# A change to a kernel

A Trainium2 kernel in Tile. Each change is traced through the code before it is run; then its result is given, and at the end why.

## The reference

~~~python
import numpy as np
import jax
import jax.numpy as jnp
def _softmax(x, axis=-1):
    return jax.nn.softmax(x, axis=axis)
def _gelu(x):
    return jax.nn.gelu(x, approximate=True)
def _silu(x):
    return jax.nn.silu(x)
def _sigmoid(x):
    return jax.nn.sigmoid(x)
def _layernorm(x, axis=-1, eps=1e-05):
    m = jnp.mean(x, axis=axis, keepdims=True)
    v = jnp.var(x, axis=axis, keepdims=True)
    return (x - m) / jnp.sqrt(v + eps)
def _scatter_add(tgt, idx, src, axis=0):
    return tgt.at[idx].add(src)
def _segment_sum(src, seg, n):
    return jax.ops.segment_sum(src, seg, n)
kernel_name = 'mk_adaln_ffn_d1_seqx_r2_4aee00'
def setup_inputs(seed: int=0):
    np.random.seed(seed)
    _w = jnp.asarray
    def _rec_inputs():
        import jax
        import jax.numpy as jnp
        _rk = jax.random.key(seed)
        x = -0.000125 + 0.9999 * jax.random.normal(jax.random.fold_in(_rk, 1), (4, 1024, 1024), jnp.float32)
        _lenS = 1024 - jax.random.randint(jax.random.fold_in(_rk, 7), (4,), 0, max(1, 1024 // 4) + 1, jnp.int32)
        _lenS2 = 1024 - jax.random.randint(jax.random.fold_in(_rk, 8), (4,), 0, max(1, 1024 // 4) + 1, jnp.int32)
        fside_BxSxS_0 = -1.52775e-05 + 0.999936 * jax.random.normal(jax.random.fold_in(_rk, 11), (4, 1024, 1024), jnp.float32)
        cond_512 = -5.03954e-05 + 1.00559 * jax.random.normal(jax.random.fold_in(_rk, 12), (4, 256), jnp.float32)
        return (x, fside_BxSxS_0, cond_512)
    x, fside_BxSxS_0, cond_512 = _rec_inputs()
    def _L0_cond_setup():
        import jax, jax.numpy as jnp
        from jax import lax
        import numpy as np
        B, T, C, TD = (8, 1024, 1024, 256)
        def _bi_wkv(r, k, v, w, u, time_emb):
            tf = jax.nn.sigmoid(jnp.sum(time_emb, axis=-1))[:, None, None]
            decay = jnp.exp(-jnp.exp(w.astype(jnp.float32)))[None, :] * (0.5 + 0.5 * tf[:, :, 0])
            kf = k.astype(jnp.float32)
            vf = v.astype(jnp.float32)
            ek = jnp.exp(jnp.minimum(kf, 30.0))
            ekv = ek * vf
            def step(carry, x):
                a, b = carry
                ekv_t, ek_t = x
                a = a * decay + ekv_t
                b = b * decay + ek_t
                return ((a, b), (a, b))
            ekv_t = jnp.swapaxes(ekv, 0, 1)
            ek_t = jnp.swapaxes(ek, 0, 1)
            init = (jnp.zeros_like(decay), jnp.zeros_like(decay))
            _, (nf, df) = lax.scan(step, init, (ekv_t, ek_t))
            _, (nb, db) = lax.scan(step, init, (ekv_t, ek_t), reverse=True)
            nf = jnp.swapaxes(nf, 0, 1)
            df = jnp.swapaxes(df, 0, 1)
            nb = jnp.swapaxes(nb, 0, 1)
            db = jnp.swapaxes(db, 0, 1)
            euk = jnp.exp(jnp.minimum(u.astype(jnp.float32)[None, None, :] + kf, 30.0))
            num = nf + nb - ekv + euk * vf
            den = df + db - ek + euk
            base = jax.nn.sigmoid(r.astype(jnp.float32)) * (num / jnp.maximum(den, 1e-08))
            out = base * (0.8 + 0.2 * tf)
            return out.astype(r.dtype)
        key = jax.random.key(seed)
        ks = jax.random.split(key, 6)
        return {'r': jax.random.normal(ks[0], (B, T, C), dtype=jnp.float32), 'k': jax.random.normal(ks[1], (B, T, C), dtype=jnp.float32), 'v': jax.random.normal(ks[2], (B, T, C), dtype=jnp.float32), 'w': jax.random.normal(ks[3], (C,), dtype=jnp.float32), 'u': jax.random.normal(ks[4], (C,), dtype=jnp.float32), 'time_emb': jax.random.normal(ks[5], (B, TD), dtype=jnp.float32)}
    _L0_cond_all = _L0_cond_setup()
    _L0_cond_in = {k: v for k, v in _L0_cond_all.items() if k in ('w', 'u')}
    del _L0_cond_all
    def _L0_ffn_setup():
        import jax, jax.numpy as jnp
        import numpy as np
        B, L, D = (4, 2048, 1024)
        DF = 4 * D
        CAPACITY_RATIO = 0.5
        key = jax.random.key(seed)
        ks = jax.random.split(key, 4)
        s = 0.02
        return {'x': jax.random.normal(ks[0], (B, L, D), dtype=jnp.float32), 'w_r': jax.random.normal(ks[1], (D,), dtype=jnp.float32) * s, 'b_r': jnp.zeros((), dtype=jnp.float32), 'w1': jax.random.normal(ks[2], (D, DF), dtype=jnp.float32) * s, 'b1': jnp.zeros((DF,), dtype=jnp.float32), 'w2': jax.random.normal(ks[3], (DF, D), dtype=jnp.float32) * s, 'b2': jnp.zeros((D,), dtype=jnp.float32)}
    _L0_ffn_all = _L0_ffn_setup()
    _L0_ffn_in = {k: v for k, v in _L0_ffn_all.items() if k in ('w_r', 'b_r', 'w1', 'b1', 'w2', 'b2')}
    del _L0_ffn_all
    return {'x': x, 'fside_BxSxS_0': fside_BxSxS_0, 'cond_512': cond_512, 'L0_cond_w': _L0_cond_in['w'], 'L0_cond_u': _L0_cond_in['u'], 'L0_ffn_w_r': _L0_ffn_in['w_r'], 'L0_ffn_b_r': _L0_ffn_in['b_r'], 'L0_ffn_w1': _L0_ffn_in['w1'], 'L0_ffn_b1': _L0_ffn_in['b1'], 'L0_ffn_w2': _L0_ffn_in['w2'], 'L0_ffn_b2': _L0_ffn_in['b2']}
def reference(x, fside_BxSxS_0, cond_512, L0_cond_w, L0_cond_u, L0_ffn_w_r, L0_ffn_b_r, L0_ffn_w1, L0_ffn_b1, L0_ffn_w2, L0_ffn_b2):
    import jax
    import jax.numpy as jnp
    def _L0_cond_ref(r, k, v, w, u, time_emb):
        import jax, jax.numpy as jnp
        from jax import lax
        import numpy as np
        B, T, C, TD = (8, 1024, 1024, 256)
        def _bi_wkv(r, k, v, w, u, time_emb):
            tf = jax.nn.sigmoid(jnp.sum(time_emb, axis=-1))[:, None, None]
            decay = jnp.exp(-jnp.exp(w.astype(jnp.float32)))[None, :] * (0.5 + 0.5 * tf[:, :, 0])
            kf = k.astype(jnp.float32)
            vf = v.astype(jnp.float32)
            ek = jnp.exp(jnp.minimum(kf, 30.0))
            ekv = ek * vf
            def step(carry, x):
                a, b = carry
                ekv_t, ek_t = x
                a = a * decay + ekv_t
                b = b * decay + ek_t
                return ((a, b), (a, b))
            ekv_t = jnp.swapaxes(ekv, 0, 1)
            ek_t = jnp.swapaxes(ek, 0, 1)
            init = (jnp.zeros_like(decay), jnp.zeros_like(decay))
            _, (nf, df) = lax.scan(step, init, (ekv_t, ek_t))
            _, (nb, db) = lax.scan(step, init, (ekv_t, ek_t), reverse=True)
            nf = jnp.swapaxes(nf, 0, 1)
            df = jnp.swapaxes(df, 0, 1)
            nb = jnp.swapaxes(nb, 0, 1)
            db = jnp.swapaxes(db, 0, 1)
            euk = jnp.exp(jnp.minimum(u.astype(jnp.float32)[None, None, :] + kf, 30.0))
            num = nf + nb - ekv + euk * vf
            den = df + db - ek + euk
            base = jax.nn.sigmoid(r.astype(jnp.float32)) * (num / jnp.maximum(den, 1e-08))
            out = base * (0.8 + 0.2 * tf)
            return out.astype(r.dtype)
        return _bi_wkv(r, k, v, w, u, time_emb)
    def _L0_ffn_ref(x, w_r, b_r, w1, b1, w2, b2):
        import jax, jax.numpy as jnp
        import numpy as np
        B, L, D = (4, 2048, 1024)
        DF = 4 * D
        CAPACITY_RATIO = 0.5
        b, l, d = x.shape
        k = int(l * CAPACITY_RATIO)
        scores = jnp.einsum('bld,d->bl', x, w_r) + b_r
        _, idx = jax.lax.top_k(scores, k)
        x_sel = jnp.take_along_axis(x, idx[:, :, None], axis=1)
        h = jax.nn.gelu(jnp.einsum('bkd,df->bkf', x_sel, w1) + b1)
        out_sel = jnp.einsum('bkf,fd->bkd', h, w2) + b2
        batch_ix = jnp.arange(b)[:, None]
        out = jnp.zeros_like(x).at[batch_ix, idx].set(out_sel)
        return out
    x = x + _L0_ffn_ref(_L0_cond_ref(x, fside_BxSxS_0, fside_BxSxS_0, L0_cond_w, L0_cond_u, cond_512), L0_ffn_w_r, L0_ffn_b_r, L0_ffn_w1, L0_ffn_b1, L0_ffn_w2, L0_ffn_b2)
    return x
_drawn_inputs = setup_inputs
def setup_inputs(seed=0):
    import zlib
    import numpy as np
    out = dict(_drawn_inputs(seed))
    spreads = {'L0_ffn_b1': (0.0, 0.1), 'L0_ffn_b2': (0.0, 0.1)}
    factors = {}
    for name, (base, spread) in spreads.items():
        noise = np.random.default_rng([zlib.crc32(name.encode()), seed]).standard_normal(out[name].shape)
        drawn = base * np.exp(spread * noise) if base else spread * noise
        out[name] = jnp.asarray(drawn.astype(out[name].dtype))
    for name, factor in factors.items():
        out[name] = (out[name] * factor).astype(out[name].dtype)
    return out
~~~

## The kernel

This version passes the check below. Parts that the changes do not touch are left out, as marked.

~~~python
from contextlib import ExitStack
from itertools import chain
import numpy as np
import concourse.bass as bass
import concourse.tile as tile
from concourse import bass_isa, mybir
from concourse.masks import make_identity
from concourse._compat import with_exitstack
F32 = mybir.dt.float32
F16 = mybir.dt.float16
BF16 = mybir.dt.bfloat16
I32 = mybir.dt.int32
AF = mybir.ActivationFunctionType
ALU = mybir.AluOpType
AX = mybir.AxisListType
PSUM = bass.MemoryType.PSUM
DRAM = bass.MemoryType.DRAM
B, T, C, F, TD = 4, 1024, 1024, 4096, 256
K = T // 2
P = 128
NT = T // P
NC = C // P
NF = F // P
NS = K // P
G = 2
FG = NF // G
FAST, FAST1 = 2, 3
SEVEN = (1, 2, 6, 7, 5, 4, 3)
NP = FG // 2
E30 = float(np.exp(np.float32(30.0)))
@with_exitstack
def adaln_ffn(ctx, tc, x, f, cond, cw, cu, w_r, b_r, w1, b1, w2, b2, out):
    nc = tc.nc
    V, A, PE, PL, SP = nc.vector, nc.scalar, nc.tensor, nc.gpsimd, nc.sync
    const = ctx.enter_context(tc.tile_pool(name="const", bufs=1))
    sm = ctx.enter_context(tc.tile_pool(name="sm", bufs=2))
    dram = ctx.enter_context(tc.tile_pool(name="dram", bufs=1, space=DRAM))
    wpool = ctx.enter_context(tc.tile_pool(name="wpool", bufs=4))
    early = ExitStack()
    rawp = early.enter_context(tc.tile_pool(name="rawp", bufs=3, side="right"))
    first = ExitStack()
    pp1 = first.enter_context(tc.tile_pool(name="pp1", bufs=1))
    pp2 = first.enter_context(tc.tile_pool(name="pp2", bufs=2))
    pq = first.enter_context(tc.tile_pool(name="pq", bufs=1, space=PSUM))
    x_rows = x.rearrange("b t c -> (b t) c")
    out_rows = out.rearrange("b t c -> (b t) c")
    yscr = [dram.tile([T, C], F32, name=f"yscr{b}") for b in range(B)]
    w1s = [dram.tile([P, 4096], F16, name=f"w1s{i}") for i in range(16)]
    w2s = [dram.tile([P, 4096], F16, name=f"w2s{i}") for i in range(16)]
    w1t = [dram.tile([P, 4096], F16, name=f"w1t{i}") for i in range(16)]
    w2t = [dram.tile([P, 4096], F16, name=f"w2t{i}") for i in range(16)]
    ident = const.tile([P, P], F32, name="ident")
    make_identity(nc, ident)
    ones = const.tile([P, P], F32, name="ones")
    PL.memset(ones, 1.0)
    iota = const.tile([P, K], F16, name="iota")
    PL.iota(iota, pattern=[[1, K]], base=0, channel_multiplier=0, allow_small_or_imprecise_dtypes=True)
    tok = const.tile([P, NT], F16, name="tok")
    PL.iota(tok, pattern=[[P, NT]], base=0, channel_multiplier=1, allow_small_or_imprecise_dtypes=True)
    after = const.tile([P, T], mybir.dt.int8, name="after")
# ... lines 61 to 64 left out
    behind = const.tile([P, NT], F32, name="behind")
    PL.iota(behind, pattern=[[-P, NT]], base=T - 1, channel_multiplier=-1, allow_small_or_imprecise_dtypes=True)
    one = const.tile([P, 1], F16, name="one")
    PL.memset(one, 1.0)
    ngd = const.tile([P, 2], F32, name="ngd")
    PL.memset(ngd[:, 0:1], -1e-8)
    PL.memset(ngd[:, 1:2], 1e-8)
    junk_a = const.tile([P, T], BF16, name="junk_a")
    junk_v = const.tile([P, K], BF16, name="junk_v")
    cols = const.tile([P, NF + 2 * NC], F32, name="cols")
# ... lines 75 to 77 left out
    small = pp1.tile([NF + 2 * NC, P], F32, name="small")
    cnd = pp1.tile([P, B * TD // P], F32, name="cnd")
    own = const.tile([P, B], F32, name="own")
    wr_b = const.tile([P, C], F32, name="wr_b")
    b2_b = const.tile([P, C], F32, name="b2_b")
    br_b = const.tile([P, 1], F32, name="br_b")
    def small_inputs():
        A.dma_start(out=small[0:NF, :], in_=b1.rearrange("(a p) -> a p", p=P))
        A.dma_start(out=small[NF : NF + NC, :], in_=cw.rearrange("(a p) -> a p", p=P))
        A.dma_start(out=small[NF + NC : NF + 2 * NC, :], in_=cu.rearrange("(a p) -> a p", p=P))
        A.dma_start(out=cnd, in_=cond.rearrange("b (q t) -> (b q) t", t=B * TD // P))
        PL.affine_select(own, ones[:, 0:B], pattern=[[-P // B, B]], compare_op=ALU.is_ge, fill=0.0, base=0, channel_multiplier=1)
        PL.affine_select(own, own, pattern=[[P // B, B]], compare_op=ALU.is_gt, fill=0.0, base=P // B, channel_multiplier=-1)
    def wide_inputs():
        SP.dma_start(out=wr_b, in_=w_r.rearrange("(o c) -> o c", o=1).to_broadcast([P, C]))
        SP.dma_start(out=br_b, in_=b_r.rearrange("(o c) -> o c", o=1).to_broadcast([P, 1]))
    def step(gen):
        return next(gen, "end") if gen is not None else "end"
    def pow2_scale(dst, src, name, room=0):
        t = sm.tile([P, 1], I32, name=f"pw_t{name}", tag="pw_t")
        e = sm.tile([P, 2], I32, name=f"pw_e{name}", tag="pw_e")
        V.tensor_scalar(t, src.bitcast(I32), 23, None, ALU.logical_shift_right)
        V.tensor_scalar(t, t, 1, None, ALU.add)
        V.tensor_scalar(t, t, 1, None, ALU.logical_shift_right)
        V.tensor_scalar(e[:, 0:1], t, -1, 205 - room, ALU.mult, ALU.add)
        V.tensor_scalar(e[:, 1:2], t, 49 + room, None, ALU.add)
        V.tensor_scalar(dst.bitcast(I32), e, 23, None, ALU.logical_shift_left)
    def sum_all(dst, src):
        r = sm.tile([P, 1], F32, name="sa_r")
        V.tensor_reduce(r, src, AX.X, ALU.add)
        ps = pm.tile([P, 1], F32, name="sa_ps", tag="pm")
        PE.matmul(ps, ones, r, start=True, stop=True)
        V.tensor_copy(dst, ps)
    dec = const.tile([P, B, NC], F32, name="dec")
    gain = const.tile([P, B, NC], F32, name="gain")
    start = const.tile([P, B, NC], F32, name="start")
    ngc = const.tile([P, B], F32, name="ngc")
    b1n = const.tile([P, 1], F32, name="b1n")
    sums = []
    def first_sums():
        r = sm.tile([P, 2], F32, name="sa_r2", bufs=1)
        for i, (_, src) in enumerate(sums):
            V.tensor_reduce(r[:, i : i + 1], src, AX.X, ALU.add)
        yield
        ps = pq.tile([P, 2], F32, name="sa_ps2", tag="kps0")
        PE.matmul(ps, ones, r, start=True, stop=True)
        for i, (dst, _) in enumerate(sums):
            V.tensor_copy(dst, ps[:, i : i + 1])
    def decays():
        psm = pq.tile([P, NF + 2 * NC], F32, name="psm", tag="num")
        PE.transpose(psm, small, ident[0 : NF + 2 * NC, 0 : NF + 2 * NC])
        V.tensor_copy(cols, psm)
        part = const.tile([P, 1], F32, name="part")
        V.tensor_reduce(part, cnd, AX.X, ALU.add)
        V.tensor_scalar(own, own, part, None, ALU.mult)
        dw = const.tile([P, NC], F32, name="dw")
# ... lines 134 to 136 left out
        csum = pq.tile([P, B], F32, name="csum", tag="den", bufs=2)
        PE.matmul(csum, ones, own, start=True, stop=True)
        tf = const.tile([P, B], F32, name="tf")
        A.activation(tf, csum, AF.Tanh, scale=0.5)
        dsc = const.tile([P, B], F32, name="dsc")
        V.tensor_scalar(dsc, tf, 0.25, 0.75, ALU.mult, ALU.add)
        for b in range(B):
            V.tensor_scalar(dec[:, b, :], dw, dsc[:, b : b + 1], None, ALU.mult)
            if b == 0:
                yield
        V.tensor_scalar(tf, tf, 0.5, 0.5, ALU.mult, ALU.add)
        V.tensor_scalar(ngc, tf, -0.1, -0.4, ALU.mult, ALU.add)
        b1s = sm.tile([P, 1], F32, name="b1s", bufs=1)
        A.activation(junk_a[:, 0:NF], b1c, AF.Square, accum_out=b1s)
        yield
        sums.append((b1n, b1s))
    def gains():
        d, c = dec.rearrange("p b n -> p (b n)"), gain.rearrange("p b n -> p (b n)")
        dn = sm.tile([P, B * NC], F32, name="dn", bufs=1)
        V.tensor_scalar(dn, d, 1.0, -1.0, ALU.subtract, ALU.mult)
        V.scalar_tensor_tensor(c, d, 1.0, dn, ALU.add, ALU.mult)
        V.tensor_scalar(c, c, 2.0**-40, None, ALU.max)
        V.reciprocal(dn, c)
        V.tensor_tensor(start.rearrange("p b n -> p (b n)"), d, dn, ALU.mult)
    w1r = w1.rearrange("(kc p) (i c) -> i p kc c", p=P, c=2 * P)
    w2r = w2.rearrange("(i a p) (h c) -> h i p a c", p=P, a=4, h=2)
    frob = [[const.tile([P, 1], F32, name=f"frob{k}{g}") for g in range(G)] for k in range(2)]
    wsc = [[const.tile([P, 2], F32, name=f"wsc{k}{g}") for g in range(G)] for k in range(2)]
    NCH = 16 // G
    def wload(k, i, name, q=SP, pool=None):
        raw = (pool or rawp).tile([P, 2048], F32, name=f"{name}{k}_{i}", tag="big" if pool else "raw")
        if k == 0:
            q.dma_start(out=raw.rearrange("p (a c) -> p a c", a=8), in_=w1r[i])
        else:
            q.dma_start(out=raw.rearrange("p (a c) -> p a c", a=4), in_=w2r[i % 2, i // 2])
        return raw
    def weight_stats(k, g):
        st = const.tile([P, NCH], F32, name=f"st{k}{g}")
# ... lines 175 to 186 left out
        pow2_scale(wsc[k][g], frob[k][g], f"w{k}{g}", room=1)
    def pin(ins):
        tc.keep_in_program_order(ins)
    state = [dict() for _ in range(B)]
    def cond_tile(b, ct):
        st = state[b]
        if ct == 0:
            st["scp"] = sm.tile([P, NT, NC], F32, name="scp")
            st["sqp"] = sm.tile([P, NC], F32, name="sqp")
# ... lines 196 to 199 left out
        def load():
            v["fk"] = cp2.tile([P, NT, P], F32, name="fk", tag="fk")
            SP.dma_start(out=v["fk"], in_=f[b].rearrange("(n p) c -> p n c", p=P)[:, :, cs])
            v["xs"] = cp2.tile([P, NT, P], F32, name="xs", bufs=3)
            SP.dma_start(out=v["xs"], in_=x[b].rearrange("(n p) c -> p n c", p=P)[:, :, cs])
        def s0():
            v["kps"] = kps = pc.tile([P, T], F32, name="kps", tag="pc")
            for n in range(NT):
                PE.transpose(kps[:, n * P : (n + 1) * P], v["fk"][:, n, :], ident)
        def exps():
            v["ek"] = cp1.tile([P, T], F32, name="ek")
            v["eu"] = cp1.tile([P, T], F32, name="eu")
            pin(A.activation(v["ek"], v["kps"], AF.Exp))
            pin(A.activation(v["eu"], v["kps"], AF.Exp, bias=uc[:, ct : ct + 1]))
        def s1():
            V.tensor_scalar(v["ek"], v["ek"], E30, gain[:, b, ct : ct + 1], ALU.min, ALU.mult)
            v["ekv"] = cp1.tile([P, T], F32, name="ekv")
            V.tensor_tensor(v["ekv"], v["ek"], v["kps"], ALU.mult)
            v["euv"] = cp1.tile([P, T], F32, name="euv")
            V.scalar_tensor_tensor(v["euv"], v["eu"], E30, v["kps"], ALU.min, ALU.mult)
            SP.dma_start(out=out[b].rearrange("(n p) c -> p n c", p=P)[:, :, cs], in_=v["xs"])
        def fore(to, src):
            v[to] = z = cp1.tile([P, T], F32, name=to)
            V.tensor_tensor_scan(z, db_, v[src], 0.0, ALU.mult, ALU.add)
            v["z" + to] = z0 = sm.tile([P, 1], F32, name="z0", bufs=4)
            V.tensor_scalar(z0, z[:, T - 1 : T], start[:, b, ct : ct + 1], None, ALU.mult)
        def back(to):
            z = v[to]
            V.tensor_tensor_scan(z[:, ::-1], db_, z[:, ::-1], v["z" + to], ALU.mult, ALU.add)
        def s2():
            fore("df", "ek")
            fore("nf", "ekv")
        def s3():
            back("nf")
        def s4():
            back("df")
            df = v["df"]
            V.scalar_tensor_tensor(df, v["eu"], E30, df, ALU.min, ALU.add)
        def relu():
            v["r0"] = r0 = cp1.tile([P, T], F32, name="r0")
            pin(A.activation(r0, v["df"], AF.Relu, bias=ngd[:, 0:1]))
        def ln():
            pin(A.activation(v["r0"], v["r0"], AF.Ln, bias=ngd[:, 1:2]))
        def recip():
            r0 = v["r0"]
            pin(A.activation(r0, r0, AF.Exp, scale=-1.0))
        def s4b():
            V.tensor_tensor(v["nf"], v["nf"], v["euv"], ALU.add)
        def s5():
            df, nf, r0 = v["df"], v["nf"], v["r0"]
            V.scalar_tensor_tensor(df, df, 1e-8, r0, ALU.max, ALU.mult)
            V.scalar_tensor_tensor(nf, nf, ngc[:, b : b + 1], r0, ALU.mult, ALU.mult)
            V.scalar_tensor_tensor(nf, df, 2.0, nf, ALU.subtract, ALU.mult)
        def s6():
            v["qps"] = qps = pc.tile([P, NT, P], F32, name="qps", tag="pc")
            for n in range(NT):
                PE.transpose(qps[:, n, :], v["nf"][:, n * P : (n + 1) * P], ident)
            v["y"] = cp1.tile([P, NT, P], F32, name="y")
            A.activation(v["y"], v["xs"], AF.Tanh, scale=0.5)
        def s7():
            y = v["y"]
            V.scalar_tensor_tensor(y, y, 1.0, v["qps"], ALU.add, ALU.mult)
            for n in range(NT):
                V.scalar_tensor_tensor(
                    junk_v[:, n % 4 * P : n % 4 * P + P], y[:, n, :], 1.0, wr_b[:, cs], ALU.mult, ALU.mult,
                    accum_out=st["scp"][:, n, ct : ct + 1],
                )
            A.activation(junk_a[:, 0:T], y.rearrange("p n c -> p (n c)"), AF.Square, accum_out=st["sqp"][:, ct : ct + 1])
        def s8():
            SP.dma_start(out=yscr[b].rearrange("(n p) c -> p n c", p=P)[:, :, cs], in_=v["y"])
        v.update(load=load, s0=s0, exps=exps, s1=s1, s2=s2, s3=s3, s4=s4, relu=relu, ln=ln, recip=recip, s4b=s4b, s5=s5, s6=s6, s7=s7, s8=s8)
        return v
    def cond_steps(b):
        tiles = [cond_tile(b, ct) for ct in range(NC)]
        def exps(t, nxt_):
            if nxt_:
                nxt_["s0"]()
            if t:
                t["relu"]()
            with tc.high_priority():
                pin(A.preload_act_table_set("natural_log_exp_and_others"))
                if t:
                    t["ln"]()
                if t:
                    t["recip"]()
                if nxt_:
                    nxt_["exps"]()
                pin(A.preload_act_table_set("gelu_apprx_tanh_and_others"))
        tiles[0]["load"]()
        exps(None, tiles[0])
# ... lines 290 to 317 left out
    def first_tile(ct):
# ... lines 319 to 324 left out
        def load():
            v["fk"] = pp2.tile([P, NT, P], F32, name="fk0")
            (A if ct == 1 else SP).dma_start(out=v["fk"], in_=f[b].rearrange("(n p) c -> p n c", p=P)[:, :, cs])
        def loadx():
            v["xs"] = pp2.tile([P, NT, P], F32, name="xs0", bufs=3)
            (A if ct < 2 else SP).dma_start(out=v["xs"], in_=x[b].rearrange("(n p) c -> p n c", p=P)[:, :, cs])
        def s0():
            v["kps"] = kps = pq.tile([P, T], F32, name="kps0")
            for n in range(NT):
                PE.transpose(kps[:, n * P : (n + 1) * P], v["fk"][:, n, :], ident)
            v["ek"] = pp2.tile([P, T], F32, name="ek0")
            A.activation(v["ek"], kps, AF.Exp)
            if ct == 0:
                V.tensor_scalar(v["ek"], v["ek"], E30, None, ALU.min)
        def s0b():
            v["eu"] = pp2.tile([P, T], F32, name="eu0")
            A.activation(v["eu"], v["kps"], AF.Exp, bias=uc[:, ct : ct + 1])
            v["y"] = pp2.tile([P, NT, P], F32, name="y0", bufs=4)
            A.activation(v["y"], v["xs"], AF.Tanh, scale=0.5)
            if ct > 1:
                PL.tensor_scalar(v["ek"], v["ek"], E30, None, ALU.min)
                PL.tensor_scalar(v["eu"], v["eu"], E30, None, ALU.min)
        def scan2(fw, bw, src):
            v[fw] = pp2.tile([P, T], F32, name=fw + "0")
            V.tensor_tensor_scan(v[fw], db_, v[src], 0.0, ALU.mult, ALU.add)
            v[bw] = pp2.tile([P, T + 1], F32, name=bw + "0")
            V.memset(v[bw][:, T : T + 1], 0.0)
            V.tensor_tensor_scan(v[bw][:, 0:T][:, ::-1], db_, v[src][:, ::-1], 0.0, ALU.mult, ALU.add)
        def sums(name, fw, bw, last):
            v[name] = ps = pq.tile([P, NT, P], F32, name=name, bufs=2 if name == "den" else 1)
            for n in range(NT):
                sl = slice(n * P, (n + 1) * P)
                PE.matmul(ps[:, n, :], v[fw][:, sl], ident, start=True, stop=False)
                PE.matmul(ps[:, n, :], v[bw][:, n * P + 1 : (n + 1) * P + 1], v["dg"], start=False, stop=False)
                PE.matmul(ps[:, n, :], v[last][:, sl], ident, start=False, stop=True)
        def s1():
            v["ekv"] = pp1.tile([P, T], F32, name="ekv0")
            if ct == 1:
                V.tensor_scalar(v["ek"], v["ek"], E30, None, ALU.min)
            V.tensor_tensor(v["ekv"], v["ek"], v["kps"], ALU.mult)
            if ct < 2:
                V.tensor_scalar(v["eu"], v["eu"], E30, None, ALU.min)
            v["euv"] = pp2.tile([P, T], F32, name="euv0")
            V.tensor_tensor(v["euv"], v["eu"], v["kps"], ALU.mult)
            SP.dma_start(out=out[b].rearrange("(n p) c -> p n c", p=P)[:, :, cs], in_=v["xs"])
        def s2():
            v["dg"] = dg = pp2.tile([P, P], F32, name="dg0")
            V.tensor_scalar(dg, ident, d, None, ALU.mult)
            scan2("df", "bb", "ek")
            scan2("nf", "nb", "ekv")
            sums("den", "df", "bb", "eu")
        def s2b():
            sums("num", "nf", "nb", "euv")
        def s3():
            v["r0"] = r0 = pp1.tile([P, NT, P], F32, name="r00")
            A.preload_act_table_set("natural_log_exp_and_others")
            A.activation(r0, v["den"], AF.Relu, bias=ngd[:, 0:1])
            A.activation(r0, r0, AF.Ln, bias=ngd[:, 1:2])
            A.activation(r0, r0, AF.Exp, scale=-1.0)
        def s4():
            r0 = v["r0"]
            v["e"] = e = pp1.tile([P, NT, P], F32, name="e0")
            V.scalar_tensor_tensor(e, v["den"], 1e-8, r0, ALU.max, ALU.mult)
        def s4b():
            r0, y, e = v["r0"], v["y"], v["e"]
            V.scalar_tensor_tensor(r0, v["num"], ngc[:, b : b + 1], r0, ALU.mult, ALU.mult)
            V.scalar_tensor_tensor(e, e, 2.0, r0, ALU.subtract, ALU.mult)
            V.scalar_tensor_tensor(y, y, 1.0, e, ALU.add, ALU.mult)
            SP.dma_start(out=yscr[b].rearrange("(n p) c -> p n c", p=P)[:, :, cs], in_=y)
        def s5():
            y = v["y"]
            for n in range(NT):
                V.scalar_tensor_tensor(
                    junk_v[:, n % 4 * P : n % 4 * P + P], y[:, n, :], 1.0, wr_b[:, cs], ALU.mult, ALU.mult,
                    accum_out=st["scp"][:, n, ct : ct + 1],
                )
            A.activation(junk_a[:, 0:T], y.rearrange("p n c -> p (n c)"), AF.Square, accum_out=st["sqp"][:, ct : ct + 1])
        v.update(load=load, loadx=loadx, s0=s0, s0b=s0b, s1=s1, s2=s2, s2b=s2b, s3=s3, s4=s4, s4b=s4b, s5=s5)
        return v
    def first_cond(extra, later):
        st = state[0]
        st["scp"] = sm.tile([P, NT, NC], F32, name="scp")
        st["sqp"] = sm.tile([P, NC], F32, name="sqp")
# ... lines 408 to 413 left out
        tiles[1]["loadx"]()
        step(later)
        tiles[0]["s0"]()
        step(later)
        tiles[0]["s0b"]()
        wide_inputs()
        for i in range(NC):
# ... lines 421 to 426 left out
            else:
                step(extra)
            if i + 1 < NC:
                tiles[i + 1]["s0"]()
                tiles[i + 1]["s0b"]()
            if i:
                tiles[i - 1]["s2b"]()
            if i < NC - 1:
                step(extra)
            tiles[i]["s2"]()
            if i == 0:
                step(later)
            if i:
                tiles[i - 1]["s4"]()
            if i > 1:
                tiles[i - 2]["s5"]()
            if i:
                tiles[i - 1]["s4b"]()
        step(extra)
        tiles[-1]["s3"]()
        tiles[-1]["s2b"]()
        tiles[-2]["s5"]()
        step(extra)
        step(later)
        both = first_sums()
        step(both)
        tiles[-1]["s4"]()
        step(both)
        tiles[-1]["s4b"]()
        tiles[-1]["s5"]()
        SP.dma_start(out=b2_b, in_=b2.rearrange("(o c) -> o c", o=1).to_broadcast([P, C]))
    def topk_steps(b):
        st = state[b]
        sc = sm.tile([P, NT], F32, name="sc")
        V.tensor_reduce(sc, st["scp"], AX.X, ALU.add)
        V.tensor_scalar(sc, sc, br_b, None, ALU.add)
        m = sm.tile([P, 1], F32, name="m")
        V.tensor_reduce(m, st["sqp"], AX.X, ALU.add)
        st["ma"] = ma = sm.tile([P, 1], F32, name="ma")
        PL.partition_all_reduce(ma, m, P, bass_isa.ReduceOp.max)
        sps = pc.tile([P, T], F32, name="sps", tag="pc")
        for n in range(NT):
            PE.transpose(sps[:, n * P : (n + 1) * P], sc[:, n : n + 1].to_broadcast([P, P]), ident)
        st["ysc"] = ysc = sm.tile([P, 2], F32, name="ysc")
        pow2_scale(ysc, ma, f"y{b}", room=2 if b >= FAST1 else 0)
        if b >= FAST1:
            bts = xp.tile([P, 4, T], F16, name="bts", tag="big")
            ysels = xp.tile([P, 2, C], F32, name="ysels", tag="big")
        yield
        rk = pm.tile([P, NT], F32, name="rk", tag="pm")
        won = sm.tile([P, NT], F32, name="won")
        for n in range(NT):
            lo = n * P
            bt = cp2.tile([P, T], F16, name="bt", bufs=3) if b < FAST1 else bts[:, n % 4, :]
# ... lines 481 to 492 left out
        rank = sm.tile([P, NT], F32, name="rank")
        V.tensor_tensor(rank, rk, won, ALU.add)
        ips = pm.tile([P, NS], F32, name="ips", tag="pm")
        for n in range(NT):
            if n % 2 == 0:
                hots = cp2.tile([P, T], F16, name="hots", tag="bt", bufs=3) if b < FAST1 else bts[:, n // 2, :]
            hot = hots[:, n % 2 * K : n % 2 * K + K]
            V.tensor_scalar(hot, iota, rank[:, n : n + 1], None, ALU.is_equal)
            for s in range(NS):
                PE.matmul(
                    ips[:, s : s + 1], hot[:, s * P : (s + 1) * P], tok[:, n : n + 1],
                    start=(n == 0 and s == 0), stop=(n == NT - 1 and s == NS - 1),
                )
        st["idx"] = idx = sm.tile([P, NS], I32, name="idx")
        V.tensor_copy(idx, ips)
        st["idg"] = idg = sm.tile([P, NS], I32, name="idg", bufs=3)
        V.tensor_scalar(idg, ips, float(b * T), None, ALU.add)
        ysel = [None] * NS
        def gather(s):
            if b == 0:
                ysel[s] = ffn.tile([P, C], F32, name=f"ysel{s}", tag=f"xb{s}")
            else:
                ysel[s] = cp2.tile([P, C], F32, name=f"ysel{s}", tag="fk") if b < FAST1 else ysels[:, s % 2, :]
            PL.indirect_dma_start(
                out=ysel[s], out_offset=None, in_=yscr[b],
                in_offset=bass.IndirectOffsetOnAxis(ap=idx[:, s : s + 1], axis=0),
                bounds_check=T - 1, oob_is_err=False,
            )
        ahead = NS if b == 0 else 2
        for s in range(ahead):
            gather(s)
        yield
        yield
        st["xT"] = xT = ffn.tile([P, NC, 2, K], F16, name="xT")
        if b >= FAST1:
            x32 = [xp.tile([P, 4, K], F32, name=f"x32{h}", tag="big") for h in range(2)]
            st["xS"] = xS = xp.tile([P, NC, 2, K], F16, name="xS", bufs=1)
        for s in range(NS):
            for h in range(2):
                ps = pm.tile([P, 4, P], F32, name="xps", tag="pm")
                for k in range(4):
                    kc = h * 4 + k
                    PE.transpose(ps[:, k, :], ysel[s][:, kc * P : (kc + 1) * P], ident)
                hi = xT[:, h * 4 : h * 4 + 4, 0, s * P : (s + 1) * P]
                lo = xT[:, h * 4 : h * 4 + 4, 1, s * P : (s + 1) * P]
                A.activation(hi, ps, AF.Copy, scale=st["ysc"][:, 0:1])
                V.scalar_tensor_tensor(lo, ps, st["ysc"][:, 0:1], hi, ALU.mult, ALU.subtract)
                if b >= FAST1:
                    A.activation(x32[h][:, :, s * P : (s + 1) * P], ps, AF.Copy)
            if s + ahead < NS:
                gather(s + ahead)
            yield
        if b >= FAST1:
            for h in range(2):
                a11, a21, a12, a22 = x32[h].rearrange("p (m a) (t c) -> a t p m c", a=2, t=2).rearrange("a t p m c -> (a t) p m c")
                left_sums(a22, a11, a21, a12, a11, a12, a21, a22)
                for q in range(2):
                    src = x32[h][:, 2 * q : 2 * q + 2, :]
                    hi, lo = [xS[:, 4 * h + 2 * q : 4 * h + 2 * q + 2, i, :] for i in range(2)]
                    A.activation(hi, src, AF.Copy, scale=st["ysc"][:, 0:1])
                    V.scalar_tensor_tensor(lo, src, st["ysc"][:, 0:1], hi, ALU.mult, ALU.subtract)
                    yield
    def base_load(b):
        st = state[b]
        st["xb"] = []
        for s in range(NS):
            t = ffn.tile([P, C], F32, name=f"xb{s}")
            PL.indirect_dma_start(
                out=t, out_offset=None, in_=x_rows,
                in_offset=bass.IndirectOffsetOnAxis(ap=st["idg"][:, s : s + 1], axis=0),
                bounds_check=B * T - 1, oob_is_err=False,
            )
            st["xb"].append(t)
    def base_bias(b, s):
        t = state[b]["xb"][s]
        V.tensor_tensor(t, t, b2_b, ALU.add)
    def h_scale(b, g):
        st = state[b]
        hb = sm.tile([P, 1], F32, name="hb")
        V.tensor_scalar(hb, st["ma"], frob[0][g], b1n, ALU.mult, ALU.add)
        V.tensor_scalar(hb, hb, 2.0, None, ALU.mult)
        hsc = sm.tile([P, 2], F32, name="hsc", bufs=3)
        pow2_scale(hsc, hb, f"h{b}{g}", room=2 if b >= FAST else 0)
        iv1 = sm.tile([P, 1], F32, name="iv1", bufs=3)
        V.tensor_tensor(iv1, st["ysc"][:, 1:2], wsc[0][g][:, 1:2], ALU.mult)
        st["hsc"], st["iv1"] = hsc, iv1
    order = []
    for b in range(B):
        for g in range(G):
            if b < FAST1:
                order += [(0, g * NCH + i) for i in range(NCH)]
            else:
                order += [(3, (g * NCH + i, t)) for i in range(0, NCH, 2) for t in range(4)]
            if b < FAST:
                order += [(1, (g * NCH // 2 + i) * 2 + h) for h in range(2) for i in range(NCH // 2)]
            else:
                order += [(2, (g, p, q)) for p in SEVEN for q in range(2)]
    NO = 2 * 16
    wt_of = {}
    def fetch(n, q=SP):
        if n >= len(order) or n in wt_of:
            return
        k, i = order[n]
        if n < NO:
            wt_of[n] = [wload(k, i, "raw", q), None]
            return
        wt = wpool.tile([P, 2, 2048], F16, name=f"w{n}", tag="w")
        if k < 2:
            SP.dma_start(out=wt.rearrange("p a c -> p (a c)"), in_=(w1s, w2s)[k][i])
        elif k == 3:
            i, t = i
            src, q = ((w1s, (0, 2)), (w1t, (1, 3)), (w1t, (0, 2)), (w1s, (3,)))[t]
            for x in range(2):
                part = src[i + x].rearrange("p (q r) -> p q r", q=4)[:, q[0] : q[-1] + 1 : 2]
                dst = wt.rearrange("p a (x r) -> p a x r", x=2)[:, 0 : len(q), x]
                SP.dma_start(out=dst, in_=part)
        else:
            g, p, q = i
            src, h, a = {1: (w2s, 0, 0), 2: (w2s, 0, 1), 3: (w2s, 1, 1), 4: (w2t, 0, 1), 5: (w2t, 0, 0), 6: (w2t, 1, 1), 7: (w2t, 1, 0)}[p]
            dst = wt.rearrange("p i (r c) -> i p r c", c=512)
            for j in range(2):
                part = src[(g * NCH // 2 + q * 2 + j) * 2 + h].rearrange("p (r a c) -> a p r c", a=2, c=512)
                SP.dma_start(out=dst[j], in_=part[a])
        wt_of[n] = [None, wt]
    converted = set()
    def split(k, wt, raw, scale, part):
        if k == 0:
            qs = slice(2 * part, 2 * part + 2)
            src = raw.rearrange("p (m q c) -> p q m c", m=4, q=4)[:, qs]
            dst = wt.rearrange("p x (y c) -> p (x y) c", c=P).rearrange("p (q l m) c -> l p q m c", q=4, l=2)
            hi, lo = dst[0][:, qs], dst[1][:, qs]
            A.activation(hi, src, AF.Copy, scale=scale)
            for q in range(2):
                V.scalar_tensor_tensor(lo[:, q], src[:, q], scale, hi[:, q], ALU.mult, ALU.subtract)
        else:
            sl = slice(part * 1024, part * 1024 + 1024)
            A.activation(wt[:, 0, sl], raw[:, sl], AF.Copy, scale=scale)
            V.scalar_tensor_tensor(wt[:, 1, sl], raw[:, sl], scale, wt[:, 0, sl], ALU.mult, ALU.subtract)
    def convert(n, part):
        if n >= NO or (n, part) in converted:
            return
        converted.add((n, part))
        k, i = order[n]
        if part == 0:
            wt_of[n][1] = wpool.tile([P, 2, 2048], F16, name=f"w{k}_{i}", tag="w")
        raw, wt = wt_of[n]
        split(k, wt, raw, wsc[k][i // NCH][:, 0:1], part)
    def right_sums(b11, b12, b21, b22):
        for out, x, y in ((b11, b12, b11), (b12, b22, b12), (b22, b22, b11), (b21, b21, b22)):
            V.tensor_tensor(out, x, y, ALU.subtract)
            yield
    def left_sums(s1, s2, s3, s4, a11, a12, a21, a22):
        for out, x, y, op in (
            (s1, a21, a22, ALU.add), (s3, a11, a21, ALU.subtract), (s2, s1, a11, ALU.subtract), (s4, a12, s2, ALU.subtract),
        ):
            V.tensor_tensor(out, x, y, op)
    def combine1_steps(tiles, stage=None):
        for i in tiles:
            raw = wload(0, i, "rawt", pool=stage)
            yield
            q = raw.rearrange("p (m q c) -> q p m c", m=4, q=4)
            yield from right_sums(*q)
            wt = stage.tile([P, 2, 2048], F16, name=f"vt{i}", tag="big") if stage else wpool.tile([P, 2, 2048], F16, name=f"vt{i}", tag="w")
            for part in range(2):
                split(0, wt, raw, wsc[0][i // NCH][:, 0:1], part)
                yield
            SP.dma_start(out=w1t[i], in_=wt.rearrange("p a c -> p (a c)"))
    def combine_steps():
        for i in range(NCH):
            raws = [wload(1, 2 * i + h, "rawt") for h in range(2)]
            yield
            (b11, b21), (b12, b22) = [r.rearrange("p (m a c) -> a p m c", m=2, a=2) for r in raws]
            yield from right_sums(b11, b12, b21, b22)
            for h in range(2):
                wt = wpool.tile([P, 2, 2048], F16, name=f"wt{i}{h}", tag="w")
                for part in range(2):
                    split(1, wt, raws[h], wsc[1][2 * i // NCH][:, 0:1], part)
                    yield
                SP.dma_start(out=w2t[2 * i + h], in_=wt.rearrange("p a c -> p (a c)"))
    def store(n):
        if 0 <= n < NO:
            k, i = order[n]
            SP.dma_start(out=(w1s, w2s)[k][i], in_=wt_of[n][1].rearrange("p a c -> p (a c)"))
    def l1_slot(b, g, n, j, fl):
# ... lines 677 to 680 left out
        ps = pm.tile([P, K], F32, name="l1", tag="pm")
# ... lines 682 to 690 left out
        if b < FAST:
            ht = ffn.tile([P, 2, K], F16, name=f"h{fl}")
            st["hs"].append(ht)
            h32 = h32p.tile([P, K], F32, name="h32")
        else:
            if not odd:
                st["h2"] = h32p.tile([P, 2, K], F32, name="h2", tag="h32")
            h2 = st["h2"]
            h32 = h2[:, odd, :]
        def act():
            A.activation(h32, ps, AF.Gelu_apprx_tanh, bias=b1c[:, fc : fc + 1], scale=iv1)
            if b < FAST:
                A.activation(ht[:, 0, :], h32, AF.Copy, scale=hsc[:, 0:1])
        def dve():
            V.scalar_tensor_tensor(ht[:, 1, :], h32, hsc[:, 0:1], ht[:, 0, :], ALU.mult, ALU.subtract)
        if b < FAST:
            return [("a", act), ("v", dve)]
        return [("a", act)] + ([("v", lambda: left_operands(b, k, h2, hsc))] if odd else [])
    def left_operands(b, k, h2, hsc):
        a11, a12, a21, a22 = h2[:, 0, 0:256], h2[:, 1, 0:256], h2[:, 0, 256:512], h2[:, 1, 256:512]
        sums = h32p.tile([P, 4, 256], F32, name="hsum", bufs=1)
        t0 = ffn.tile([P, 2, 2, 256], F16, name="t0", tag=f"h{k}")
        t1 = ffn.tile([P, 2, 2, 256], F16, name="t1", tag=f"h{NP + k}")
        t2 = hx.tile([P, 2, 2, 256], F16, name=f"t2{k}")
        t3 = hx.tile([P, 2, 1, 256], F16, name=f"t3{k}")
# ... lines 716 to 721 left out
    def couple_steps(b, g, i, n):
        st = state[b]
        xT, xS, hsc, iv1 = st["xT"], st["xS"], st["hsc"], st["iv1"]
        h2 = xp.tile([P, 2, 2, K], F32, name="h2c", tag="big")
# ... lines 726 to 729 left out
        def gelu(x, e, cs, src=None):
            fc = 2 * (i + x) + e
            dst = h2[:, x, e, cs]
            A.activation(dst, dst if src is None else src, AF.Gelu_apprx_tanh, bias=b1c[:, fc : fc + 1], scale=iv1)
        def after(p, x, acc):
# ... lines 735 to 737 left out
            elif p in (2, 5, 4):
                dst = h[:, int(p == 5), lo if p == 2 else hi]
                V.tensor_tensor(dst, acc, dst, ALU.add)
                if p == 5:
                    gelu(x, 1, hi)
# ... lines 743 to 747 left out
        for p in SEVEN:
# ... lines 749 to 753 left out
            for x in range(2):
                if not again:
                    banks[bank, x] = pm.tile([P, 512], F32, name=f"l1_{bank}", tag="pm")
# ... lines 757 to 764 left out
    def seven_steps(b, n):
# ... lines 766 to 770 left out
        def mm(p, q, tb, pairs):
            wt = wt_of[n[p, q]][1].rearrange("p i (l m c) -> p l i m c", l=2, m=2)
            chain_ = {1: 0, 6: 0, 5: 0, 3: 0, 2: 1, 7: 2, 4: 2}[p]
            if p in (1, 2, 7) and (chain_, tb) not in banks:
                banks[chain_, tb] = pm.tile([P, 512], F32, name=f"acc{chain_}", tag="pm")
# ... lines 776 to 787 left out
        def read(acc, dsts):
            def go():
                for s, cs in dsts:
                    V.scalar_tensor_tensor(xb[s][:, cs], acc, iv2, xb[s][:, cs], ALU.mult, ALU.add)
            return go
        to = {1: (0, lo), 2: (0, lo), 6: (2, lo), 7: (2, hi), 5: (2, hi), 4: (2, lo), 3: (0, hi)}
# ... lines 794 to 799 left out
    def l2_slot(b, g, n, i, half, j):
# ... lines 801 to 804 left out
        for s in (2 * j, 2 * j + 1):
            if i == 0:
                st["acc"][s] = pm.tile([P, 512], F32, name="acc", tag="pm")
# ... lines 808 to 811 left out
                PE.matmul(acc, ht[:, 0, ss], wt[:, 0, a, :], start=(i == 0 and a == 0), stop=False)
                PE.matmul(acc, ht[:, 0, ss], wt[:, 1, a, :], start=False, stop=False)
                PE.matmul(acc, ht[:, 1, ss], wt[:, 0, a, :], start=False, stop=(last_i and a == 3))
        if not last_i:
            return None
        iv2, hsl = st["iv2"], slice(half * 512, (half + 1) * 512)
        pairs = [(st["xb"][s], st["acc"][s]) for s in (2 * j, 2 * j + 1)]
        def fin():
            for xb, acc in pairs:
                V.scalar_tensor_tensor(xb[:, hsl], acc, iv2, xb[:, hsl], ALU.mult, ALU.add)
        return fin
    def scatter(b, s):
        st = state[b]
        ins = PL.indirect_dma_start(
            out=out_rows, out_offset=bass.IndirectOffsetOnAxis(ap=st["idg"][:, s : s + 1], axis=0),
            in_=st["xb"][s], in_offset=None, bounds_check=B * T - 1, oob_is_err=False,
        )
        for other in st["scat"]:
            tc.declare_no_dep(ins.ins, other.ins, reason="the ranks are a permutation: no two slots hold the same token")
        st["scat"].append(ins)
    stats = weight_stats(0, 0)
    with tc.manual_schedule():
        later = decays()
        first_cond(stats, later)
        first.close()
        pc = ctx.enter_context(tc.tile_pool(name="pc", bufs=1, space=PSUM))
        pm = ctx.enter_context(tc.tile_pool(name="pm", bufs=6, space=PSUM))
        ffn = ctx.enter_context(tc.tile_pool(name="ffn", bufs=1))
        h32p = ctx.enter_context(tc.tile_pool(name="h32p", bufs=2))
        conds = ExitStack()
        cp1 = conds.enter_context(tc.tile_pool(name="cp1", bufs=1))
        cp2 = conds.enter_context(tc.tile_pool(name="cp2", bufs=2))
        stats2 = weight_stats(1, 0)
        step(stats2)
        fetch(0)
        fetch(1)
        for n, _ in enumerate(topk_steps(0)):
            if n == 0:
                step(stats)
            if n == 3:
                h_scale(0, 0)
                for p in range(3):
                    convert(p // 2, p % 2)
                fetch(2, PL)
        stats = stats2
    tc.no_sync_barrier()
    gains()
    later = []
    n = -1
    prep = None
    xp = None
    def last_cond_done():
        nonlocal xp, prep
        conds.close()
        xp = ctx.enter_context(tc.tile_pool(name="xp", bufs=5, reuse_waits="tile"))
        return
        yield
    for b in range(B):
        st = state[b]
        st["acc"] = [None] * NS
        st["scat"] = []
        if b == FAST:
            early.close()
            hx = ctx.enter_context(tc.tile_pool(name="hx", bufs=1, side="right", reuse_waits="tile"))
        base_load(b)
        nxt = None
        if b + 1 < B:
            nxt = chain(cond_steps(b + 1), last_cond_done() if b + 2 == B else (), topk_steps(b + 1))
        if b == FAST - 1:
            prep = chain(combine_steps(), combine1_steps(range(NCH)))
        s = 0
        s0 = 20 if b >= FAST1 else 4
        pace = {"l1": (6, 8, 5, 99)[b], "l2": 99, "l7": 3, "lc": 99}
        for g in range(G):
            st["hs"], st["ops"] = [], []
            seven = None
            if b < FAST1:
                work = [("l1", i, j, 0) for i in range(NCH) for j in range(2)]
            else:
                work = [("lc", i, j, 0) for i in range(0, NCH, 2) for j in range(14)]
            first2 = len(work)
            if b < FAST:
                work += [("l2", i, j, h) for h in range(2) for i in range(NCH // 2) for j in range(2)]
            else:
                work += [("l7", p, q, tb) for p in range(7) for q in range(2) for tb in range(2)]
            for w, (kind, i, j, half) in enumerate(work):
                head = {"l1": j == 0, "l2": j == 0, "l7": half == 0, "lc": j % 4 == 0}[kind]
                n += head
                if head:
                    fetch(n + 2)
                    if n + 3 >= NO and prep is None:
                        fetch(n + 3)
                if w == first2:
                    st["iv2"] = sm.tile([P, 1], F32, name="iv2")
                    V.tensor_tensor(st["iv2"], st["hsc"][:, 1:2], wsc[1][g][:, 1:2], ALU.mult)
                acts, dves = [q for q in later if q[0] == "a"], [q for q in later if q[0] == "v"]
                fins = [q for q in later if q[0] == "f"]
                later = []
                for q in acts + fins:
                    q[1]()
                if kind in ("l7", "lc"):
                    for q in dves:
                        q[1]()
                    dves = []
                if kind == "l1":
                    later += l1_slot(b, g, n, j, 2 * i + j)
                elif kind == "lc":
                    if j == 0:
                        couple = couple_steps(b, g, g * NCH + i, n)
                    later += next(couple)
                elif kind == "l2":
                    fin = l2_slot(b, g, n, i, half, j)
                    if fin:
                        later.append(("f", fin))
                else:
                    if w == first2:
                        seven = seven_steps(b, {(p, q): n + 2 * k + q for k, p in enumerate(SEVEN) for q in range(2)})
                    later += next(seven)
                if b == 0:
                    convert(n + 1, j)
                    if j == 1:
                        store(n)
                    if s in (15, 31):
                        stats = weight_stats(*((0, 1) if s == 15 else (1, 1)))
                        step(stats)
                    elif s % 3 != 2 or s in (29, 44):
                        step(stats)
                if nxt is not None and w % pace[kind] != 2:
                    step(nxt)
                for q in dves:
                    q[1]()
                for _ in range(2 if b == FAST - 1 else s % 2):
                    step(prep)
                if s0 <= s < s0 + NS:
                    base_bias(b, s - s0)
                if g == 0 and w == len(work) - 2:
                    h_scale(b, 1)
                if g == 1 and w == len(work) - 1 and b + 1 < B:
                    while step(nxt) != "end":
                        pass
                    while step(prep) != "end":
                        pass
                    if b + 2 == B:
                        prep = combine1_steps(range(NCH, 2 * NCH), xp)
                    h_scale(b + 1, 0)
                s += 1
        for q in later:
            q[1]()
        later = []
        for q in range(NS):
            scatter(b, (q + 2) % NS if b >= FAST else q)
_INS = [
    'x', 'fside_BxSxS_0', 'cond_512', 'L0_cond_w', 'L0_cond_u', 'L0_ffn_w_r', 'L0_ffn_b_r',
    'L0_ffn_w1', 'L0_ffn_b1', 'L0_ffn_w2', 'L0_ffn_b2',
]
_OUTS = [((4, 1024, 1024), 'float32')]
def kernel(**inputs):
    import numpy as _np
    import concourse.bacc as _bacc
    import concourse.tile as _tile
    from concourse import mybir as _mybir
    from concourse.bass_utils import run_bass_kernel_spmd as _run
    nc = _bacc.Bacc("TRN2", target_bir_lowering=False, num_devices=1)
    arrays, args = {}, []
    for name in _INS:
        a = _np.ascontiguousarray(inputs[name])
        if a.ndim == 0:
            a = a.reshape(1)
        arrays[f"in_{name}_dram"] = a
        args.append(nc.dram_tensor(f"in_{name}_dram", a.shape, _mybir.dt.from_np(a.dtype), kind="ExternalInput").ap())
    for i, (shape, dtype) in enumerate(_OUTS):
        dt = _mybir.dt.from_np(_np.dtype(dtype))
        args.append(nc.dram_tensor(f"out_{i}_dram", shape, dt, kind="ExternalOutput").ap())
    with _tile.TileContext(nc) as tc:
        adaln_ffn(tc, *args)
    r = _run(nc, [arrays], core_ids=[0])
    got = tuple(r.results[0][f"out_{i}_dram"] for i in range(len(_OUTS)))
    return got[0]
~~~

## The check

Each version is built for the chip and then run in the instruction-level simulator with its race detector on. The run must end, and the outputs must be finite and agree with the reference within bounds. A version can fail by a data race, a semaphore race, a deadlock, NaN or inf, wrong values, a read of memory that it has not written, or a refusal by the build. The simulator fills memory that was never written with NaN and refuses most reads of bytes that still belong to an earlier tile. Tile gives a tile its slot at its first write; tiles of one tag take their slots in the order in which the code first writes them, while other ready work may be reordered; a deadlock over slots is found when the kernel is built.

## Change 1, to the kernel above

~~~diff
--- before.py
+++ after.py
@@ -940,7 +940,7 @@
                     step(nxt)
                 for q in dves:
                     q[1]()
-                for _ in range(2 if b == FAST - 1 else s % 2):
+                for _ in range(2 if b == FAST - 1 else s % 2 if s > 14 else 0):
                     step(prep)
                 if s0 <= s < s0 + NS:
                     base_bias(b, s - s0)
~~~

### Trace

1. The single hunk changes the trip count of `step(prep)` in the work loop. For `b == FAST - 1` (b = 1) it stays 2. For other b it goes from `s % 2` to `s % 2 if s > 14 else 0`. Touched: the trace position of `combine1_steps(range(NCH, 2 * NCH), xp)`, pool `xp` tag "big" (bufs=5, 8 KiB tiles), DRAM `w1t[8..15]`, and the prefetch test `prep is None`. No new instruction, operand or name.

2. Which b is affected? The expression parses as `2 if b == 1 else (s % 2 if s > 14 else 0)`. At b = 0 `prep` is None and `step` does nothing. At b = 1 the count is unchanged and the end drain exhausts the generator. During b = 2 `prep` is that exhausted chain. At the end of b = 2 (`b + 2 == B`) it becomes `combine1_steps(range(8, 16), xp)`. Only b = 3 sees a difference. `prep` stays non-None, so `fetch(n + 3)` is off at b = 3 in both versions.

3. Steps per tile: `wload`, yield (1); `right_sums`, four yields (2 to 5); `wt` allocation with split part 0 (6); part 1 (7). `SP.dma_start(out=w1t[i], ...)` runs at the start of the next step. Tile i = 8 + m is stored at step 7m + 8: w1t[8] at 8, w1t[9] at 15, then 22, 29, 36, 43, 50, and w1t[15] at 57.

4. Work at b = 3: per g, 4 couples × 14 "lc" items = 56, plus 7 × 2 × 2 = 28 "l7" items, so 84. g = 0 is s = 0..83, g = 1 is s = 84..167. The end drain is skipped because `b + 1 < B` is false.

5. Step k falls at s = 2k − 1 before and s = 2k + 13 after (first at s = 15). New stores: w1t[8] s = 29, [9] 43, [10] 57, [11] 71, [12] 85, [13] 99, [14] 113, [15] 127. Old: 15, 29, 43, 57, 71, 85, 99, 113. All 57 steps fit below s = 167.

6. Is any `w1t` read traced before its store? The readers are `fetch` entries `(3, (g * NCH + i, t))`; t = 1, 2 use `w1t`, reading `src[i + x]` for x = 0, 1. "lc" heads fall at j = 0, 4, 8, 12, and each head calls `fetch(n + 2)`. Let N be the entry (8, t=0). The g = 0 "l7" heads are at w = 56, 58, …, 82; w = 80 has n = N − 2 and fetches (8, 0) from `w1s`; w = 82 fetches (8, 1), reading w1t[8], [9].

7. Table of first read against new store:
- w1t[8], [9]: read s = 82; stored 29, 43.
- w1t[10], [11]: s = 84 has n = N; s = 88, 92, 96 have N+1..N+3. s = 96 fetches N+5 = (10, 1). Stored 57, 71.
- w1t[12], [13]: couple at s = 98; its j = 12 is s = 110. Stored 85, 99.
- w1t[14], [15]: couple at s = 112; j = 12 is s = 124, n = N+11, fetching N+13 = (14, 1). Stored 113 and 127.

8. The last row fails. At s = 124 `fetch` runs `part = src[i + x]...[:, q[0] : q[-1] + 1 : 2]` with src = `w1t`, q = (1, 3), i + x = 15, and issues `SP.dma_start(out=dst, in_=part)`. Step 57 comes at s = 127. At s = 126 (couple i = 6, j = 0, n = N+12) `fetch` takes N+14 = (14, 2) and reads w1t[15] again, still before the store. In the old version the store at s = 113 preceded both, with 11 items of margin; the shift is 14.

9. Does anything else write w1t[15]? The only writer is the line in `combine1_steps`; the b = 1 call covers `range(NCH)`, tiles 0..7. So both reads have no earlier writer in trace order. Tile tracks dependencies from access history, so the later store is ordered behind the reads as write after read. That removes a race but guarantees that the DMAs read unwritten DRAM on every schedule.

10. Slots in "big": `raw` and `wt` live across steps beside `h2c` and the `x32` tiles from topk. The shift is exactly one couple period (14 items, 7 steps), so the phase against "lc" items is preserved, and at most raw, wt and h2c compete for five slots; tiles crossing into "l7" meet no printed "big" allocation. No slot cycle follows from the printed lines. The release points in couple_steps and seven_steps are left out.

11. `wsc[0][1]`, the scale used by `split`, is produced at b = 0, long before either placement.

12. Weighing: the certain fault is the fetch at s = 124 reading the DRAM tile w1t[15] before its only write. A simulator refusal would come at that DMA; otherwise the NaN fill would flow through the last couple's matmuls, gelu and second layer into batch 3's output. The unwritten read is met first, NaN is its consequence. The forecast is failure by a read of unwritten memory.

Verdict before the run: it reads memory that it has not written, or goes out of bounds (chance of passing: 3 in 100).

### Result

The version produced NaN or inf.

~~~text
NonfiniteError: w1t15_129 has 262144 nan elements, 100%
~~~

## Trying a fix

Steps 7 and 8 found this: `w1t15_129` is w1t[15], and 262144 is 128 × 2048, the two of four quarters that fetch (14, 1) reads. A repair can trace step 57 before s = 124; lowering the new threshold keeps a delayed start and needs no extra steps.

~~~diff
--- before.py
+++ after.py
@@ -941,5 +941,5 @@
                 for q in dves:
                     q[1]()
-                for _ in range(2 if b == FAST - 1 else s % 2 if s > 14 else 0):
+                for _ in range(2 if b == FAST - 1 else s % 2 if s > 10 else 0):
                     step(prep)
                 if s0 <= s < s0 + NS:
~~~

Step k now falls at s = 2k + 9, so w1t[15] is stored at s = 123, one item before its first read; the earlier tiles have wider margins. The phase against the couples moves by four items, but raw, vt and h2c still need fewer than the five slots of "big". Left-out lines of couple_steps could hold a tile longer, a small risk. Chance of passing: 93 in 100.

The patched version passed the check.

The run confirms that a start after s = 10 lets the version pass; the patched version was not run on a chip. It cures the fault, with the store at s = 123 before the read at s = 124, a margin of one item. It gives up four of the fourteen items of delay. By the counts, extra steps in the "l7" items might also serve. That "big" needs fewer than five slots rested partly on left-out lines.

## Why change 1 failed

The rule comes from the code: a `w1t` tile must be stored by `combine1_steps` before `fetch` traces a read of it, because Tile orders a read only behind writes traced earlier. In the original kernel the earlier start of `prep` at b = 3 protected both reads. By the code, a chip would load stale DRAM bytes as batch 3 weights (not run).

The trace in hindsight. The forecast of failure and its cause were right; the kind of failure was not, since the run reported NaN rather than a read of unwritten memory. Step 8 decided it, on the counts of steps 3 to 7, and those steps hold. Step 12 expected a refusal at the DMA, or else NaN carried into the output; the message names the DRAM tile itself, not batch 3's output. Step 10 rested partly on left-out lines of `couple_steps` and `seven_steps`; the failing version and the patched version were both built and run, so neither has a slot deadlock in "big". The trace named no second fault, and the patched version showed none.

To carry over. When a change moves the writes of a tile later in program order, or its reads earlier, find where each write and each first read is traced and check that the write comes first. Here that means the loop index of each `w1t` store, against the index at which the prefetch `fetch(n + 2)` first reads that tile.
